# A change to a kernel

A Trainium2 kernel in raw Bass. Each change is traced through the code before it is run; then its result is given, and at the end why.

## The inputs

The reference program's inputs, by name, type and shape:

~~~text
x: float32 [4, 512, 128]
ctx_1024: float32 [4, 32, 128]
mask_BxSxS2_bf1: bool [4, 512, 32]
mask_BxS2_bf1: bool [4, 32]
mask_BxS2_ff1: float32 [4, 32]
L0_xattn_qkv_w: float32 [384, 128]
L0_xattn_qkv_b: float32 [384]
L0_xattn_sa_out_w: float32 [128, 128]
L0_xattn_sa_out_b: float32 [128]
L0_xattn_in_proj_w: float32 [384, 128]
L0_xattn_in_proj_b: float32 [384]
L0_xattn_mha_out_w: float32 [128, 128]
L0_xattn_mha_out_b: float32 [128]
L0_xattn_lin1_w: float32 [512, 128]
L0_xattn_lin1_b: float32 [512]
L0_xattn_lin2_w: float32 [128, 512]
L0_xattn_lin2_b: float32 [128]
L0_xattn_ln1_g: float32 [128]
L0_xattn_ln1_b: float32 [128]
L0_xattn_ln2_g: float32 [128]
L0_xattn_ln2_b: float32 [128]
L0_xattn_ln3_g: float32 [128]
L0_xattn_ln3_b: float32 [128]
L0_ffn_w_switch: float32 [128, 8]
L0_ffn_b_switch: float32 [8]
L0_ffn_w1: float32 [8, 128, 512]
L0_ffn_b1: float32 [8, 512]
L0_ffn_w2: float32 [8, 512, 128]
L0_ffn_b2: float32 [8, 128]
L1_xattn_Wq: float32 [128, 128]
L1_xattn_Wkv: float32 [128, 256]
L1_xattn_Wo: float32 [128, 128]
L1_ffn_slot_query: float32 [1, 16, 128]
L1_ffn_d_Wq: float32 [128, 128]
L1_ffn_d_Wk: float32 [128, 128]
L1_ffn_d_Wv: float32 [128, 128]
L1_ffn_d_Wo: float32 [128, 128]
L1_ffn_d_bq: float32 [128]
L1_ffn_d_bk: float32 [128]
L1_ffn_d_bv: float32 [128]
L1_ffn_d_bo: float32 [128]
L1_ffn_c_Wq: float32 [128, 128]
L1_ffn_c_Wk: float32 [128, 128]
L1_ffn_c_Wv: float32 [128, 128]
L1_ffn_c_Wo: float32 [128, 128]
L1_ffn_c_bq: float32 [128]
L1_ffn_c_bk: float32 [128]
L1_ffn_c_bv: float32 [128]
L1_ffn_c_bo: float32 [128]
L1_ffn_e_ln_g: float32 [16, 128]
L1_ffn_e_ln_b: float32 [16, 128]
L1_ffn_e_W1: float32 [16, 128, 512]
L1_ffn_e_b1: float32 [16, 512]
L1_ffn_e_Wg: float32 [16, 128, 512]
L1_ffn_e_bg: float32 [16, 512]
L1_ffn_e_W2: float32 [16, 512, 128]
L1_ffn_e_b2: float32 [16, 128]
L2_xattn_Wq: float32 [64, 128]
L2_xattn_Wk: float32 [64, 128]
L2_xattn_Wv: float32 [64, 128]
L2_xattn_Wout: float32 [128, 64]
L2_ffn_w_g: float32 [128, 8]
L2_ffn_c_fc: float32 [8, 128, 512]
L2_ffn_c_proj: float32 [8, 512, 128]
L3_xattn_wq: float32 [128, 128]
L3_xattn_bq: float32 [128]
L3_xattn_wk: float32 [128, 128]
L3_xattn_bk: float32 [128]
L3_xattn_wv: float32 [128, 128]
L3_xattn_bv: float32 [128]
L3_xattn_wo: float32 [128, 128]
L3_xattn_bo: float32 [128]
L3_ffn_router_w: float32 [8, 128]
L3_ffn_w1: float32 [8, 128, 256]
L3_ffn_b1: float32 [8, 256]
L3_ffn_w2: float32 [8, 256, 128]
L3_ffn_b2: float32 [8, 128]
~~~

## The kernel

This version passes the check below. Parts that the changes do not touch are left out, as marked.

~~~python
from contextlib import ExitStack
import numpy as np
import concourse.bass as bass
from concourse import mybir
ALU = mybir.AluOpType
ACT = mybir.ActivationFunctionType
AX = mybir.AxisListType
F32 = mybir.dt.float32
BF16 = mybir.dt.bfloat16
F32R = mybir.dt.float32r
U8 = mybir.dt.uint8
U32 = mybir.dt.uint32
P = 128
B = 4
# ... lines 15 to 17 left out
C = S // P
# ... lines 19 to 27 left out
ATT = {
    "L0": dict(H=8, nk=NK, dh=16, scale=16 ** -0.5),
    "L1": dict(H=2, nk=NK, dh=64, scale=64 ** -0.5),
    "CB": dict(H=16, nk=SLOTS, dh=8, scale=8 ** -0.5),
    "L2": dict(H=1, nk=NK, dh=64, scale=64 ** -0.5),
    "L3": dict(H=16, nk=NK, dh=8, scale=8 ** -0.5),
# ... lines 34 to 44 left out
def attention(n):
    a = ATT[n]
    return ([("score", n, u) for u in range(a["nu"])] + [("maxima", n)]
            + [("prob", n, g) for g in range(0, a["G"], a["at_once"])] + [("mix", n)])
def folded(n):
    return [("fscore", n), ("fsoft", n), ("turn", "soft", ATT[n]["H"], None, None), ("fout", n)]
def banks_used(q):
    return ATT[q[1]]["at_once"] if q[0] == "prob" else 1 if q[0] == "up" else 0
SEQ0 = [("stats", None, "x"), ("scale", "xn"), ("fuse",), ("turn", "xn", D, None, None), ("keys",), ("out", "L0so"),
        ("stats", "out", "r"), ("scale", "xn"), ("turn", "xn", D, "1", "mo"), ("heads",), ("project", "L0q"),
        *attention("L0"),
        ("out", "L0o"),
        ("stats", "out", "r"), ("scale", "xn"), ("turn", "xn", D, "2", "l2"), *[("up", f) for f in range(4)], ("down",),
        ("stats", "out", "r"), ("scale", "x3"), ("gain",), ("stats", "x3", "x"), ("scale", "xn"),
        ("turn", "xn", D, None, None), ("router", "wr0"),
        ("choose", "m0"), ("count", "m0"), ("place", "m0"), ("invert",)]
SEQ1 = [("stats", "m0", "x"), ("scale", "xn"), ("turn", "xn", D, None, None), *folded("L1"),
        ("stats", "out2", "x"), ("scale", "xn"), ("turn", "xn", D, None, "CB"), ("project", "Dk"), ("values",),
        ("dscore", 0), ("dscore", 1), ("dturn", 0), ("dturn", 1), ("daverage",)]
SEQ2 = [("project", "CBq"), *attention("CB"), ("out", "CBo"),
        ("stats", "out", "x"), ("scale", "xn"), ("turn", "xn", D, None, None), *folded("L2"),
        ("stats", "out2", "x"), ("scale", "xs"), ("turn", "xs", D, None, None), ("router", "wr2"),
        ("choose", "m2"), ("count", "m2"), ("place", "m2")]
SEQ3 = [("stats", "m2", "x"), ("scale", "xn"), ("turn", "xn", D, None, "L3"), ("project", "L3q"), *attention("L3"),
# ... lines 69 to 75 stand in the diff
WHOLE_TURN = sum(q[0] == "turn" for q in SEQ0 + SEQ1 + SEQ2) - 1
LAST_TURN = sum(q[0] == "turn" for q in SEQ0 + SEQ1 + SEQ2 + SEQ3) - 1
TURNS_TO_SLOTS = sum(q[0] == "turn" for q in SEQ0 + SEQ1)
# ... lines 79 to 99 left out
CONSTS = [("ident", 128), ("tri", 128), ("ones", 128), ("first", 8), ("pair", 2 * B * C), ("base2", 8), ("tokid", 16), ("pos", 5), ("chunk", C), ("parity", 2)]
# ... lines 101 to 127 left out
def constants():
# ... lines 129 to 131 left out
    out[:, slice(*CON_AT["tri"])] = p[:, None] <= p[None, :]
    out[:, slice(*CON_AT["ones"])] = 1.0
# ... lines 134 to 155 left out
def build(nc, ins, out):
    ctx = ExitStack()
    with ctx:
# ... lines 159 to 249 left out
        tri = sb("tri", [P, P], BF16)
        ones = sb("ones", [P, P], BF16)
# ... lines 252 to 295 left out
        res_d = {"m0": nc.dram_tensor("res0", (B * S, D), F32, kind="Internal").ap(),
                 "m2": nc.dram_tensor("res2", (2 * B * S, D), F32, kind="Internal").ap()}
        ps = [ctx.enter_context(nc.psum_tensor(f"ps{i}", [P, 512], F32)) for i in range(8)]
# ... lines 299 to 320 left out
        back = tile_sems("back")
# ... lines 322 to 324 left out
        var_ready, rstd_ready = tile_sems("var_ready"), tile_sems("rstd_ready")
# ... lines 326 to 344 left out
        x_high, x_low, low_ready = sem("x_high"), sem("x_low"), sem("low_ready")
# ... lines 346 to 356 left out
        def K(name):
            return con[:, slice(*CON_AT[name])]
        ident = K("ident")
        def bc(ap, shape, axes):
            for i in axes:
                ap = ap.unsqueeze(i)
            return ap.to_broadcast(shape)
        units0 = {"m0": 0, "whole": 4 * E, "m2": 4 * E + C * B}
        done0 = {"m0": 0, "whole": E, "m2": E + B}
# ... lines 366 to 379 left out
        PLACED = {"m0": dict(cap=CAP0, eg=2, ranks=1, whole=0), "m2": dict(cap=CAP2, eg=1, ranks=2, whole=1)}
# ... lines 381 to 399 left out
        def stores(name, experts):
            before = 0 if name == "m0" else 16 * PLACED["m0"]["nb"] * E // 2
            return before + 16 * PLACED[name]["nb"] * experts
        @block.sync
        def _(sp):
# ... lines 405 to 412 left out
            moe_load(sp, "m0", moe_w, 512, ld_m0)
            sp.wait_ge(zeroed, 1)
            for name, a in PLACED.items():
                nb = E * a["nb"]
                if name == "m2":
                    sp.dma_start(tok_d[name].rearrange("(p b) d -> p b d", b=nb), bc(zero[:, :], [P, nb, D + 1], [1])).then_inc(cleared, 16)
                nb = a["ranks"] * B * C
                sp.dma_start(res_d[name].rearrange("(p b) d -> p b d", b=nb), bc(zero[:, 0:D], [P, nb, D], [1])).then_inc(cleared, 16)
# ... lines 421 to 443 left out
            def placed_traffic(name, k):
                a = PLACED[name]
                g0 = PLACED["m0"]["groups"]
# ... lines 447 to 456 left out
                for t in range(B):
                    for q in range(a["ranks"]):
                        rows = slice(q * B * S + t * S, q * B * S + (t + 1) * S)
                        sp.dma_start(yg[:, q, C * t:C * t + C, :], res_d[name][rows, :].rearrange("(c p) d -> p c d", p=P)).then_inc(back[t], 16)
# ... lines 461 to 463 left out
            placed_traffic("m0", 0)
# ... lines 465 to 478 left out
                sp.dma_start(out[t].rearrange("(c p) d -> p c d", p=P), x[:, C * t:C * t + C, :]).then_inc(stored, 16)
            sp.wait_ge(stored, 16 * B)
# ... lines 481 to 488 stand in the diff
            def turn(src, width, affine, fold):
                k = n["turn"]
# ... lines 491 to 497 stand in the diff
                    if k == 0 and t == 0:
                        pe.wait_ge(ld_c, 16)
# ... lines 500 to 507 left out
            def project(name):
                k = n["turn"] - 1
                n["proj"] += 1
                w = wq[name]
                width = w.shape[1]
                def stage(t):
                    pe.wait_ge(xT_ready, 4 * k + t + 1)
                    mm(ps[2 * t + 1][0:width, :], w, xT[:, t, :], start=True, stop=True).then_inc(proj_mm, 1)
                return stage
            def out_tokens(name):
                w = wout[name]
                width = w.shape[0]
                k = n["turn"] - 1
# ... lines 521 to 526 stand in the diff
                    if name == "L0so":
                        pe.wait_ge(fused, 1)
                    for c in range(C):
                        last = mm(ps[2 * t + 1][:, cols(c)], xT[0:width, t, cols(c)], w, start=True, stop=True)
                    last.then_inc(out_mm, 1)
                return stage
            def up(f):
                k, blk = n["turn"] - 1, n["blk"]
                n["blk"] += 1
                def stage(t):
                    if f == 0:
                        pe.wait_ge(xT_ready, 4 * k + t + 1)
                        pe.wait_ge(ld_w2, 32)
                    if f >= 2:
                        pe.wait_ge(blk_sb[t], blk - 1)
                    mm(ps[2 * t + 1 - f % 2][:, :], W("L0l1")[:, cols(f)], xT[:, t, :], start=True, stop=True).then_inc(blk_mm[t], 1)
                return stage
            def down():
                blk = n["blk"]
                def stage(t):
                    pe.wait_ge(blk_sb[t], blk)
                    for c in range(C):
                        for f in range(4):
                            last = mm(ps[2 * t + 1][:, cols(c)], big[:, f, t, cols(c)], W("L0l2")[:, cols(f)], start=f == 0, stop=f == 3)
                    last.then_inc(out_mm, 1)
                return stage
            def score(name, u):
                a = ATT[name]
                R, H, cpu, PD = (a[i] for i in ("R", "H", "cpu", "PD"))
                proj, smax, n_att = n["proj"] - 1, n["smax"], n["att"]
                n["smax"] += 1
                def stage(t):
                    if u == 0:
                        pe.wait_ge(kr_ready, KV[name] + 1)
                        pe.wait_ge(proj_ready, 4 * proj + t + 1)
# ... lines 562 to 564 left out
                    if u >= 2:
                        pe.wait_ge(s_max[t], smax - 1)
                    for i in range(cpu):
                        o = ps[2 * t + u % 2][:, i * R:(i + 1) * R]
                        if name == "L3":
                            mm(o, row0_r[:, :].to_broadcast([P, P]), bc(m3r[:, t, :], [P, H, NK], [1]), start=True, stop=False)
# ... lines 571 to 573 left out
            def maxima(name):
                H, smax = ATT[name]["H"], n["smax"]
                def stage(t):
                    pe.wait_ge(s_max[t], smax)
                    for c in range(C):
                        last = nc.tensor.transpose(ps[2 * t][0:H, cols(c)], mx[:, C * t + c, 0:H], ident)
                    last.then_inc(m_turned, 1)
                n["att"] += 1
                return stage
            def prob(name, g0):
                a = ATT[name]
                RB, H, PD, m = (a[i] for i in ("RB", "H", "PD", "at_once"))
                att, blk = n["att"] - 1, n["blk"]
                n["blk"] += m
                rows = PD // a["G"]
                def stage(t):
                    if g0 == 0:
                        pe.wait_ge(mT_ready, 4 * att + t + 1)
                        pe.wait_ge(negs, 2)
                    else:
                        pe.wait_ge(blk_sb[t], blk)
# ... lines 595 to 602 left out
            def mix(name):
                a = ATT[name]
                hb, dh = a["hb"], a["dh"]
                blk = n["blk"]
                n["mix"] += 1
                group = lambda j: 32 * j // (hb * dh)
                mine = lambda j: K(name + "_of")[:, 32 * j % (hb * dh):32 * j % (hb * dh) + 32]
                def stage(t):
                    pe.wait_ge(kv_ready, KV[name] + 1)
                    pe.wait_ge(blk_sb[t], blk)
# ... lines 613 to 621 left out
            def fscore(name):
                k, R = n["turn"] - 1, ATT[name]["R"]
                n["smax"] += 1
                def stage(t):
                    pe.wait_ge(xT_ready, 4 * k + t + 1)
                    pe.wait_ge(f_sb, 3)
                    for q in range(C):
                        c = 2 * (q % 2) + q // 2 if name == "L1" else q
                        last = mm(ps[2 * t + 1][:, R * q:R * (q + 1)], xT[:, t, cols(c)], KF[name][:, t, :], start=True, stop=True)
                    last.then_inc(s_mm[t], 1)
                return stage
            def fsoft(name):
                n["after_average"] = 1
            def fout(name):
                k = n["turn"] - 1
# ... lines 637 to 646 left out
            def router(name):
                k = n["turn"] - 1
                def stage(t):
                    pe.wait_ge(xT_ready, 4 * k + t + 1)
                    for c in range(C):
                        last = mm(ps[2 * t + 1][:, c * E:(c + 1) * E], xT[:, t, cols(c)], wr[name], start=True, stop=True)
                    last.then_inc(lg_mm, 1)
                return stage
            def values():
                k = n["turn"] - 1
                def stage(t):
                    pe.wait_ge(xT_ready, 4 * k + t + 1)
                    for c in range(C):
                        last = mm(ps[2 * t][:, cols(c)], xT[:, t, cols(c)], W("Dv"), start=True, stop=True)
                    last.then_inc(dv_mm, 1)
                return stage
            def dscore(g):
                proj = n["proj"] - 1
                def stage(t):
                    if g == 0:
                        pe.wait_ge(proj_ready, 4 * proj + t + 1)
                    else:
                        pe.wait_ge(dv_sb, t + 1)
                    mm(ps[2 * t + 1 - g][:, :], qblk[:, 8 * g:8 * g + 8, :].rearrange("p h s -> p (h s)"), qT[:, t, :],
                       start=True, stop=True).then_inc(blk_mm[t], 1)
                n["blk"] += 1
                return stage
            def dturn(g):
                def stage(t):
                    pe.wait_ge(dnorm[t], g + 1)
                    for c in range(C):
                        last = nc.tensor.transpose(ps[2 * t + 1 - g][:, cols(c)], big[:, g, t, cols(c)], ident)
                    last.then_inc(dp_mm[t], 1)
                return stage
            def daverage():
                def stage(t):
                    pe.wait_ge(dp_sb[t], 2)
                    o = ps[2 * t][:, 0:2 * P]
                    for c in range(C):
                        last = mm(o, r[:, C * t + c, :], probs_T(t, c), start=c == 0, stop=c == C - 1)
                    last.then_inc(da_mm, 1)
                return stage
            def scale(where):
                n["normed"] += 1
# ... lines 691 to 696 stand in the diff
                    o = ps[2 * t][:, 0:C * E]
                    mm(o, tri[:, :], oh[:, C * t:C * t + C, :].rearrange("p a b -> p (a b)"), start=True, stop=False)
                    for c in range(C * t + C - 1):
                        later = min(C, C * t + C - 1 - c)
                        last = mm(o[:, (C - later) * E:], ones[:, :], bc(oh[:, c, :], [P, later, E], [1]),
                                  start=False, stop=c == C * t + C - 2)
                    last.then_inc(cum_mm, 1)
# ... lines 704 to 709 stand in the diff
                        last = mm(ps[1][:, 0:2 * E], rank_hot[:, c, :], named[:, c, :, :].rearrange("p a b -> p (a b)"),
                                  start=c == 0, stop=c == B * C - 1)
                    if t == B - 1:
                        last.then_inc(inv_mm, 1)
                return stage
            def fuse():
                def stage(t):
                    if t == 0:
                        pe.wait_ge(ld_vo, 16)
                        pe.wait_ge(ld_c, 32)
                        mm(ps[7][:, 0:D], W("L0v"), W("L0so"), start=True, stop=True)
                        mm(ps[7][:, D:2 * D], V("L0bv").to_broadcast([P, P]), W("L0so"), start=True, stop=True).then_inc(fuse_mm, 1)
                return stage
            def keys():
                def stage(t):
                    if t == 0:
                        pe.wait_ge(ld_w, 16)
                        pe.wait_ge(fused, 2)
                        prepare("L0", keys_in)
# ... lines 729 to 735 stand in the diff
                pe.wait_ge(kv_rep, k + 1)
                kb_, vb_ = (6, 7) if name == "L0" else (0, 1)
# ... lines 738 to 761 left out
            def count_second():
                nb = B * C
                for c in range(nb):
                    mm(ps[2][:, 0:(nb + 1) * E], ones[:, :], bc(oh[:, c, :], [P, nb + 1, E], [1]), start=c == 0, stop=False)
                pe.wait_ge(oh_ready, 2 * B + 1)
                o = ps[2][:, E:(nb + 1) * E]
                mm(o, tri[:, :], oh[:, nb:2 * nb, :].rearrange("p a b -> p (a b)"), start=False, stop=False)
                for c in range(nb - 1):
# ... lines 770 to 778 stand in the diff
                mm(o, low, x_high_, start=False, stop=True).then_inc(h_mm, 1)
# ... lines 780 to 785 stand in the diff
                        if t >= 1:
                            pe.wait_ge(h_act, n["h"] - 3)
                        product(ps[2 + f][:, :], w1_high["m2"][:, 0, cols(f)], w1_low["m2"][:, 0, cols(f)],
# ... lines 789 to 803 left out
                    results(t, units)
                    units = nxt
            def placed(name, k, loaded, bias, prepares):
# ... lines 807 to 812 stand in the diff
                if name == "m0":
                    mm(ps[2][:, 0:SLOTS], W("Dq"), V("sqT", 0, SLOTS), start=True, stop=True).then_inc(dq_mm, 1)
                    fold_weights()
                if name == "m2":
                    whole_expert(loaded)
# ... lines 818 to 825 stand in the diff
                    pe.wait_ge(split, 8)
                def turn_group(g):
                    if name == "m2":
# ... lines 829 to 837 left out
                def hidden(i):
# ... lines 839 to 841 left out
                    if name == "m0" and i == 0:
                        pe.wait_ge(qblk_ready, 1)
                    for f in range(4):
                        if name == "m0" and i == 0 and f == 3:
# ... lines 846 to 879 left out
                if name == "m0":
                    turn_group(1)
                for i in range(a["n"]):
                    nxt = hidden(i + 1) if i + 1 < a["n"] else None
                    results(i, units)
# ... lines 885 to 892 stand in the diff
                    e, t = divmod(i, B)
                    if e == 0:
                        pe.wait_ge(x_low, t + 1)
# ... lines 896 to 910 left out
                    last.then_inc(y_mm, 1)
                units = [hidden(i) for i in range(B)]
# ... lines 913 to 918 stand in the diff
                        pe.wait_ge(y_used, t - 1)
                    mine = slice(C * E * t, C * E * (t + 1))
# ... lines 921 to 924 left out
                    if i + B < E * B:
                        units.append(hidden(i + B))
# ... lines 927 to 932 stand in the diff
                def unit(j):
                    q = j // 3
# ... lines 935 to 938 left out
                for i in range(2 * SE):
                    k, gated, j = i // 8, i // 4 % 2, i % 4
                    e = 4 * k + j
                    last = mm(ps[3 + gated][quad(j), :], hTm[:, quad(e)], unit(i), start=k == 0, stop=k == QK - 1)
                    if i == 2 * SE - 1:
# ... lines 944 to 949 stand in the diff
                last.then_inc(slot_mm, 1)
                pe.wait_ge(slot_rows, 4)
# ... lines 952 to 959 left out
                nc.tensor.transpose(ps[7][:, 0:P], orow[:, :], ident).then_inc(slot_mm, 1)
                pe.wait_ge(slot_rows, 6)
# ... lines 962 to 975 stand in the diff
        def _(act):
            A = nc.scalar.activation
            n = dict(turn=0, proj=0, blk=0, h=0, moe=0, norm=0, scale=0, smax=0, soft=0)
            def turn(src, width, affine, fold):
                k = n["turn"]
                n["turn"] += 1
                def stage(t):
                    act.wait_ge(turned, 4 * k + t + 1)
                    if affine:
                        A(xT[:, t, :], ps[2 * t][:, :], ACT.Identity, bias=V("b" + affine), scale=V("g" + affine)).then_inc(xT_ready, 1)
# ... lines 986 to 992 left out
            def project(name):
                k = n["proj"]
                n["proj"] += 1
                bias = {"L0q": "L0bq", "Dk": "Dbk", "CBq": "CBbq", "L3q": "L3bq"}.get(name)
                def stage(t):
                    act.wait_ge(proj_mm, 4 * k + t + 1)
                    A(qT[:, t, :], ps[2 * t + 1][:, :], ACT.Identity, bias=V(bias) if bias else 0.0).then_inc(proj_ready, 1)
                    if name in ("L0q", "CBq", "L3q"):
                        A(qR[:, t, :], ps[2 * t + 1][:, :], ACT.Identity,
                          bias=V(bias) if bias else 0.0).then_inc(qR_ready, 1)
                return stage
            def prob(name, g0):
                a = ATT[name]
                RB, m = a["RB"], a["at_once"]
                blk = n["blk"]
                n["blk"] += m
                def stage(t):
                    if name == "L3":
                        act.wait_ge(masks, 1)
                    bias = m3c[:, t:t + 1] if name == "L3" else 0.0
                    for g in range(g0, g0 + m):
                        act.wait_ge(blk_mm[t], blk + g - g0 + 1)
                        A(big[0:RB, g, t, :], ps[2 * t + 1 - g % 2][0:RB, :], ACT.Exp, bias=bias, scale=a["scale"]).then_inc(blk_sb[t], 1)
                return stage
            def fsoft(name):
                smax, f = n["smax"], n["soft"]
                n["soft"] += 1
                def stage(t):
                    act.wait_ge(s_max[t], smax)
                    A(soft(name, t), soft(name, t), ACT.Exp, scale=ATT[name]["scale"]).then_inc(f_exp, 1)
                return stage
            def counted(name, u=None):
                n["smax"] += 1
            def up(f):
                blk = n["blk"]
                n["blk"] += 1
                def stage(t):
                    act.wait_ge(blk_mm[t], blk + 1)
                    A(big[:, f, t, :], ps[2 * t + 1 - f % 2][:, :], ACT.Relu, bias=V("L0bl1", f)).then_inc(blk_sb[t], 1)
                return stage
            def dscore(g):
                blk = n["blk"]
                n["blk"] += 1
                def stage(t):
                    act.wait_ge(dmax[t], g + 1)
                    A(big[:, g, t, :], ps[2 * t + 1 - g][:, :], ACT.Exp, bias=dm[:, t, g:g + 1],
                      scale=ATT["CB"]["scale"], accum_out=dsum[:, t, g:g + 1]).then_inc(blk_sb[t], 1)
                return stage
            def dturn(g):
                def stage(t):
                    act.wait_ge(dp_mm[t], g + 1)
                    A(big[:, 2 + g, t, :], ps[2 * t + 1 - g][:, :], ACT.Identity).then_inc(dp_sb[t], 1)
                return stage
            def stats(added, dst):
                n["norm"] += 1
                return None
            def scale(where):
                k, norm = n["scale"], n["norm"]
                n["scale"] += 1
                src = r if norm in (2, 3, NORM_X3) else x
                dst = {"xn": xn, "xs": xs, "x3": xn}[where]
                def stage(t):
                    act.wait_ge(nm_ready, 4 * k + t + 1)
                    for c in range(C * t + C - ACT_SHARE, C * t + C):
                        last = A(dst[:, c, 0:D], src[:, c, :], ACT.Identity, bias=negmean[:, c:c + 1], scale=rstd[:, c:c + 1])
                    last.then_inc(tok_act, 1)
# ... lines 1059 to 1064 left out
                def stage(t):
                    if t == B - 1:
                        round_keys("L0")
                return stage
            make = dict(stats=stats, scale=scale, turn=turn, project=project, prob=prob, up=up, dscore=dscore, dturn=dturn, score=counted, fscore=counted, fsoft=fsoft)
# ... lines 1070 to 1122 left out
            placed("m0", 0, ACT.Relu, "m0b1")
# ... lines 1124 to 1138 left out
        def _(dve):
            v = nc.vector
            n = dict(chain=0, out=0, smax=0, att=0, lg=0, norm=0, fold=0, two=0, mix=0, soft=0)
# ... lines 1142 to 1148 left out
            def stats(added, dst):
                n["norm"] += 1
                fold, out_k = n["fold"], n["out"]
                if added in ("out", "out2"):
                    n["out"] += 1
                d = r if dst == "r" else x
                def stage(t):
# ... lines 1156 to 1158 left out
                    if added == "out":
                        dve.wait_ge(out_mm, 4 * out_k + t + 1)
                        bank = ps[2 * t + 1]
                        if out_k == 0 and t == 0:
                            dve.wait_ge(fused, 2)
                        before = d[:, tt, :] if out_k else bc(ROW("so_b"), [P, C, D], [1])
                        link(v.tensor_tensor(d[:, tt, :], before, bank[:, :].rearrange("p (c d) -> p c d", c=C), ALU.add))
                    elif added == "out2":
# ... lines 1167 to 1171 left out
                    elif added == "x3":
# ... lines 1173 to 1175 left out
                    elif added:
                        fetched(added, t)
# ... lines 1178 to 1184 left out
                    i.then_inc(var_ready[t], 1)
                return stage
            def scale(where):
                k = n["norm"]
                src = r if (where == "xn" and k in (2, 3)) or where == "x3" else x
                dst = {"xn": xn, "xs": xs, "x3": xn}[where]
                def stage(t):
                    dve.wait_ge(rstd_ready[t], k)
                    for c in range(C - ACT_SHARE):
                        i = v.tensor_scalar(dst[:, C * t + c, 0:D], src[:, C * t + c, :], mv[:, C * t + c, 0:1],
# ... lines 1195 to 1198 left out
                    if where == "xs":
                        i = v.tensor_copy(xs[:, chunks(t), D], K("tokid")[:, chunks(t)])
                    i.then_inc(tok_ready, 1)
                return stage
            def turn(src, width, affine, fold):
# ... lines 1204 to 1206 left out
            def score(name, u):
                a = ATT[name]
                R, H, cpu = (a[i] for i in ("R", "H", "cpu"))
                n["smax"] += 1
                smax = n["smax"]
                def stage(t):
                    dve.wait_ge(s_mm[t], smax)
                    c0 = C * t + u * cpu
                    src = ps[2 * t + u % 2][:, 0:cpu * R].rearrange("p (c h k) -> p c h k", c=cpu, h=H)
                    v.tensor_reduce(mx[:, c0:c0 + cpu, 0:H], src, AX.X, ALU.max).then_inc(s_max[t], 1)
                return stage
            def maxima(name):
                H, att = ATT[name]["H"], n["att"]
                n["att"] += 1
                def stage(t):
                    dve.wait_ge(m_turned, 4 * att + t + 1)
                    v.tensor_copy(mT[0:H, t, :], ps[2 * t][0:H, :]).then_inc(mT_ready, 1)
                return stage
            def fscore(name):
                n["smax"] += 1
                smax, H = n["smax"], ATT[name]["H"]
                def stage(t):
                    dve.wait_ge(s_mm[t], smax)
                    s_ = ps[2 * t + 1][:, 0:C * ATT[name]["R"]].rearrange("p (c h k) -> p c h k", c=C, h=H)
                    mask = bc(madd_t[:, t, :, :], [P, C, H, NK], [2]) if name == "L1" else bc(madd2[:, t, :], [P, C, H, NK], [1, 1])
                    top = mx[:, chunks(t), 0:H]
                    link(v.tensor_tensor(soft(name, t), s_, mask, ALU.add))
                    link(v.tensor_reduce(top, soft(name, t), AX.X, ALU.max))
                    v.tensor_tensor(soft(name, t), soft(name, t), bc(top, [P, C, H, NK], [3]), ALU.subtract).then_inc(s_max[t], 1)
                return stage
            def fsoft(name):
                f, H = n["soft"], ATT[name]["H"]
                n["soft"] += 1
                def stage(t):
                    dve.wait_ge(f_exp, 4 * f + t + 1)
                    total = rs[:, chunks(t), 0:H]
                    link(v.tensor_reduce(total, soft(name, t), AX.X, ALU.add))
                    link(v.reciprocal(total, total))
                    v.tensor_tensor(soft(name, t), soft(name, t), bc(total, [P, C, H, NK], [3]), ALU.mult).then_inc(tok_ready, 1)
                return stage
            def mix(name):
                att, k = n["att"] - 1, n["mix"]
                n["mix"] += 1
                def stage(t):
                    dve.wait_ge(z_mm, 4 * k + t + 1)
                    if 4 * k + t:
                        dve.wait_ge(mixed, 4 * k + t)
                    link(v.reciprocal(rz[:, :], ps[2 * t + 1][:, :]))
                    dve.wait_ge(av_mm, 4 * att + t + 1)
                    v.tensor_tensor(xT[:, t, :], ps[2 * t][:, :], rz[:, :], ALU.mult).then_inc(mixed, 1)
                return stage
            def router(name):
                k = n["lg"]
                n["lg"] += 1
                def stage(t):
                    dve.wait_ge(lg_mm, 4 * k + t + 1)
                    s_ = ps[2 * t + 1][:, 0:C * E].rearrange("p (c e) -> p c e", e=E)
                    if name == "wr0":
                        link(v.tensor_tensor(lg[:, chunks(t), :], s_, bc(ROW("sw_b"), [P, C, E], [1]), ALU.add))
                    else:
                        link(v.tensor_copy(lg[:, chunks(t), :], s_))
                return stage
            def values():
                def stage(t):
                    dve.wait_ge(dv_mm, t + 1)
                    v.tensor_copy(r[:, chunks(t), :], ps[2 * t][:, :].rearrange("p (c d) -> p c d", c=C)).then_inc(dv_sb, 1)
                return stage
            def dscore(g):
                blk = dblk0 + g
                def stage(t):
                    dve.wait_ge(blk_mm[t], blk + 1)
                    link(v.tensor_reduce(dm[:, t, g:g + 1], ps[2 * t + 1 - g][:, :], AX.X, ALU.max))
                    v.tensor_scalar(dm[:, t, g:g + 1], dm[:, t, g:g + 1], -ATT["CB"]["scale"], None, ALU.mult).then_inc(dmax[t], 1)
# ... lines 1280 to 1282 left out
                def stage(t):
                    dve.wait_ge(blk_sb[t], dblk0 + g + 1)
                    link(v.reciprocal(drs[:, t, g:g + 1], dsum[:, t, g:g + 1]))
                    v.tensor_scalar(big[:, g, t, :], big[:, g, t, :], drs[:, t, g:g + 1], None, ALU.mult).then_inc(dnorm[t], 1)
                return stage
            def daverage():
                def stage(t):
# ... lines 1290 to 1292 left out
                    link(v.tensor_tensor(pair[:, :, :], ps[2 * t][:, 0:2 * P].rearrange("p (h s) -> p h s", h=SE),
                                         bc(K("CB_dim"), [P, SE, SLOTS], [2]), ALU.mult))
# ... lines 1295 to 1298 left out
            def first_largest(src, dst, kk):
                m = kk.stop - kk.start
                link(v.tensor_reduce(gm[:, kk], src, AX.X, ALU.max))
                link(v.tensor_tensor(gt[:, kk, :], src, bc(gm[:, kk], [P, m, E], [2]), ALU.is_equal))
                link(v.tensor_tensor(gt[:, kk, :], gt[:, kk, :], bc(K("first"), [P, m, E], [1]), ALU.mult))
                link(v.tensor_reduce(gs[:, kk], gt[:, kk, :], AX.X, ALU.max))
                v.tensor_tensor(dst, gt[:, kk, :], bc(gs[:, kk], [P, m, E], [2]), ALU.is_equal).then_inc(oh_ready, 1)
            def places(counted, kk, capacity, base):
# ... lines 1307 to 1310 left out
                link(v.tensor_tensor(g, counted, bc(K(base), [P, m, E], [1]), ALU.add))
# ... lines 1312 to 1315 left out
                def stage(t):
                    first_largest(lg[:, chunks(t), :], oh[:, chunks(t), :], chunks(t))
                return stage
            def place(name):
                k = 0 if name == "m0" else 1
                def stage(t):
# ... lines 1322 to 1330 left out
                    v.tensor_tensor(rank_hot[:, chunks(t), :], bc(ranks, [P, C, P], [1]), bc(rank[:, chunks(t)], [P, C, P], [2]),
# ... lines 1332 to 1341 left out
            def prepared(name):
# ... lines 1343 to 1359 left out
                if b:
                    v.tensor_tensor(o, i_, bc(ROW(b)[0:RB, :], [RB, B, PD], [1]), ALU.add).then_inc(v_sb, 1)
# ... lines 1362 to 1364 left out
                def stage(t):
                    if t == 0:
                        dve.wait_ge(fuse_mm, 1)
                        v.tensor_tensor(W("L0v"), ps[7][:, 0:D], ident, ALU.add).then_inc(fused, 1)
                        dve.wait_ge(ld_r0, 16)
                        v.tensor_tensor(ROW("so_b"), ROW("so_b"), ps[7][:, D:2 * D], ALU.add).then_inc(fused, 1)
                return stage
            def keys():
# ... lines 1373 to 1378 stand in the diff
                def stage(t):
                    if t == B - 1:
# ... lines 1381 to 1388 stand in the diff
            def fold_keys():
                dve.wait_ge(f_mm, 1)
# ... lines 1391 to 1394 left out
                for c in range(2):
                    v.tensor_tensor(vf_t["L1"][:, :, c, :, :], bc(part(1, P), [P, B, 2, NK], [2]),
                                    bc(K("L1_dim"), [P, B, 2, NK], [1, 3]), ALU.mult)
                v.tensor_copy(vf_t["L2"], bc(part(3, 64), [64, B, C, NK], [2])).then_inc(f_sb, 1)
# ... lines 1399 to 1403 left out
            def folded_values():
                dve.wait_ge(f_mm, 3)
                v.tensor_copy(VF["L1"][:, :, :], ps[3][:, :].rearrange("p (b d) -> p b d", b=B))
                for c in range(2):
                    i = v.tensor_scalar(VF["L2"][:, :, D * c:D * c + D], ps[4][:, :].rearrange("p (b d) -> p b d", b=B),
                                        K("parity")[:, c:c + 1], None, ALU.mult)
                i.then_inc(f_sb, 1)
            def slot_queries():
                dve.wait_ge(dq_mm, 1)
                link(v.tensor_scalar(dqT[:, :], ps[2][:, 0:SLOTS], V("Dbq"), None, ALU.add))
                v.tensor_tensor(qblk[:, :, :], bc(dqT[:, :], [P, SE, SLOTS], [1]), bc(K("CB_dim"), [P, SE, SLOTS], [2]),
                                ALU.mult).then_inc(qblk_ready, 1)
            def set_masks():
# ... lines 1417 to 1423 left out
                v.tensor_scalar(m3r[:, :, :], mask3[:, :, :], -1.0, 1e4 / ATT["L3"]["scale"], ALU.add, ALU.mult).then_inc(masks, 1)
            def second_largest():
                v.scalar_tensor_tensor(out=lg2[:, :, :], in0=oh[:, 0:nb, :], scalar=-BIG, in1=lg[:, :, :],
                                       op0=ALU.mult, op1=ALU.add)
                v.tensor_tensor(ga[:, :, :], lg[:, :, :], bc(gm[:, :], [P, nb, E], [2]), ALU.subtract).then_inc(gate_e, 1)
# ... lines 1429 to 1437 left out
            def evacuate(name, k):
                a = PLACED[name]
                nb_, gb_, eg = a["nb"], a["gb"], a["eg"]
                g0 = 0 if name == "m0" else PLACED["m0"]["groups"]
                def group(g):
# ... lines 1443 to 1454 left out
                    if name == "m2":
                        number = xg[:, g % 2, 0:gb_ * (D + 1)].rearrange("p (b d) -> p b d", d=D + 1)[:, :, D]
                        at = 40 + (a["whole"] + g) * gb_
                        link(v.tensor_scalar(dest_f[:, g % 2, :], K("pos"), first_n[:, g + 1:g + 2], float(B * S), ALU.is_ge, ALU.mult))
# ... lines 1459 to 1462 left out
                for i_ in range(a["n"]):
# ... lines 1464 to 1471 left out
                    if name == "m0":
# ... lines 1473 to 1482 left out
            def fetched(name, t):
                ranks = PLACED[name]["ranks"]
                dve.wait_ge(back[t], 16 * (1 if name == "m0" else 3))
# ... lines 1486 to 1512 left out
            evacuate("m0", 0)
# ... lines 1514 to 1562 left out
            link(v.tensor_tensor(lg2[:, :, :], lg2[:, :, :], bc(gs[:, :], [P, nb, E], [2]), ALU.mult))
# ... lines 1564 to 1575 left out
            v.tensor_tensor(b2_blocks, bc(b2m3[:, :], [P, C, D], [1]), bc(K("chunk"), [P, C, D], [2]), ALU.mult)
# ... lines 1577 to 1587 left out
            link(v.tensor_tensor(ga[:, :, :], ga[:, :, :], bc(gs[:, :], [P, nb, E], [2]), ALU.mult))
# ... lines 1589 to 1592 left out
            v.tensor_tensor(gate[:, :, :], lg2[:, :, :], bc(gs[:, :], [P, nb, E], [2]), ALU.mult).then_inc(gate_ready, 1)
# ... lines 1594 to 1597 left out
        def _(pool):
            g_ = nc.gpsimd
            heads_in = keys_in.rearrange("p (b k) -> p b k", b=B)
            n = dict(norm=0, chain=0, turn=0, scale=0)
# ... lines 1602 to 1610 left out
            def stats(added, dst):
                n["norm"] += 1
                k = n["norm"]
                def stage(t):
                    pool.wait_ge(var_ready[t], k)
# ... lines 1616 to 1624 left out
            def turn(src, width, affine, fold):
                k = n["turn"]
                n["turn"] += 1
                normed = n["scale"] - 1
                if not fold:
                    return None
                def stage(t):
                    pool.wait_ge(tok_ready, 4 * k + t + 1)
                    pool.wait_ge(tok_act, 4 * normed + t + 1)
                    tt = slice(C * t, C * t + C)
                    over = lambda ap: bc(ap, [P, C, D], [1])
# ... lines 1636 to 1646 left out
            def scale(where):
                n["scale"] += 1
            def gain():
                k = n["scale"] - 1
                def stage(t):
                    pool.wait_ge(x3_dve, t + 1)
                    pool.wait_ge(tok_act, 4 * k + t + 1)
                    tt = slice(C * t, C * t + C)
                    g_.tensor_tensor(xn[:, tt, :], xn[:, tt, :], bc(ROW("g3"), [P, C, D], [1]), ALU.mult).then_inc(x3_gain, 1)
                return stage
            def up(f):
# ... lines 1658 to 1661 left out
                def stage(t):
                    tt = slice(C * t, C * t + C)
                    g_.tensor_tensor(x[:, tt, :], x[:, tt, :], bc(ROW("b3"), [P, C, D], [1]), ALU.add).then_inc(b3_in, 1)
                return stage
            def maxima(name):
                if name not in ("CB", "L3"):
                    return None
                mix, w, width, loaded = ("m2", moe_w, 512, ld_m2) if name == "CB" else ("m3", w3, 256, ld_m3)
                def stage(t):
                    if t == 0:
                        pool.wait_ge(loaded, 32 * E)
                    for e in (2 * t, 2 * t + 1):
                        link(g_.tensor_copy(w1_high[mix][:, e, :], w[:, e, 0:width]))
                        g_.tensor_tensor(w1_low[mix][:, e, :], w[:, e, 0:width], w1_high[mix][:, e, :].bitcast(F32),
                                         ALU.subtract).then_inc(split, 1)
                return stage
            def router(name):
                if name != "wr3":
                    return None
                def stage(t):
                    pool.wait_ge(x_high, B + t + 1)
                    g_.tensor_tensor(xnR[:, t, :], xT[:, t, :], qTR[:, t, :].bitcast(F32), ALU.subtract).then_inc(x_low, 1)
                return stage
            def choose(name):
                def stage(t):
                    pool.wait_ge(oh_ready, t + 1)
                    tt = slice(C * t, C * t + C)
                    g_.tensor_tensor(named[:, tt, :, :], bc(oh[:, tt, :], [P, C, 2, E], [2]),
                                     bc(K("pair")[:, 2 * C * t:2 * C * t + 2 * C].rearrange("p (c j) -> p c j", j=2), [P, C, 2, E], [3]),
                                     ALU.mult).then_inc(named_ready, 1)
                return stage if name == "m0" else None
# ... lines 1693 to 1705 left out
            def place(name):
                k = 0 if name == "m0" else 1
                if name == "m0":
                    return None
                def stage(t):
                    if t == 0:
                        pool.wait_ge(cleared, 48)
                    pool.wait_ge(idx_ready, 4 * k + t + 1)
                    for c in range(C * t, C * t + C):
                        send(name, c)
                return stage
            def repeat(name, keys):
# ... lines 1718 to 1721 left out
                g_.tensor_copy(rep[:, :, 0:a["RB"]].rearrange("p b (h k) -> p b h k", h=a["hb"]),
                               bc(keys, [P, B, a["hb"], a["nk"]], [2])).then_inc(kv_rep, 1)
            def keys_by_heads(name):
# ... lines 1725 to 1728 left out
                for b in range(B):
                    i = g_.tensor_tensor(KB[name][0:PD, b, :].rearrange("p (h k) -> p h k", h=H),
                                     bc(kts[0:PD, b * nk:(b + 1) * nk], [PD, H, nk], [1]),
                                     bc(K(name + "_dim")[0:PD, :], [PD, H, nk], [2]), ALU.mult)
                i.then_inc(kb_ready, 1)
            def values_by_heads(name):
# ... lines 1735 to 1738 left out
                sel = K(name + "_sel")[0:RB, :]
                over = lambda ap: ap.rearrange("p b (g h d) -> p (b g) h d", h=a["hb"], d=dh)
                i = g_.tensor_tensor(over(VB[name]), over(vr[:, :, :]), bc(sel, [P, B * G, a["hb"], dh], [1, 3]), ALU.mult)
# ... lines 1742 to 1750 left out
                def stage(t):
                    if t == 0:
                        by_heads("L0")
                return stage
            make = dict(keys=keys, heads=heads, project=project, gain=gain, choose=choose, place=place, stats=stats, scale=scale, turn=turn, up=up, maxima=maxima, router=router)
# ... lines 1756 to 1773 left out
            deliver("m0", 0)
# ... lines 1775 to 1793 left out
def kernel(**inputs):
# ... lines 1795 to 1833 left out
    given = {
        "x": i["x"], "con": constants(), "neg": head_signs(),
        "sq": np.concatenate([squares[k] for k, _ in SQUARES], axis=1), "wout2": T(i["L2_xattn_Wout"]),
        "col": np.concatenate([columns[k] for k, _ in COLUMNS], axis=1),
# ... lines 1838 to 1858 left out
~~~

## The check

Each version is built for the chip and then run in the instruction-level simulator with its race detector on. The run must end, and the outputs must be finite and agree with the reference within bounds. A version can fail by a data race, a semaphore race, a deadlock, NaN or inf, wrong values, a read of memory that it has not written, or a refusal by the build. The simulator fills memory that was never written with NaN and refuses most reads of bytes that still belong to an earlier tile.

## Change 1, to the kernel above

~~~diff
--- before.py
+++ after.py
@@ -69,7 +69,9 @@
         ("out", "L3o"), ("stats", "out", "x"), ("scale", "xn"), ("turn", "xn", D, None, None), ("router", "wr3")]
 NORM_X3 = 4
 ACT_SHARE = 2
-BUSY = 14
+FILL_TAIL = 18
+FILL_TURN = {1: (6, 4, 4, 0), 2: (0, 5, 2, 0), 3: (36, 8, 0, 0), 4: (20, 7, 5, 0), 6: (5, 3, 0, 0),
+             7: (0, 5, 0, 0), 9: (6, 4, 0, 0), 10: (34, 12, 4, 4), 11: (0, 5, 0, 0)}
 SENT = 16 * (2 * B * C + 2)
 ROW_TURN = sum(q[0] == "turn" for q in SEQ0) - 1
 ROW_SCALE = sum(q[0] == "scale" for q in SEQ0) - 1
@@ -481,8 +483,13 @@
         @block.tensor
         def _(pe):
             mm = nc.tensor.matmul
-            n = dict(turn=0, proj=0, smax=0, att=0, blk=0, g=0, h=0, normed=0, after_average=0, mix=0)
+            n = dict(turn=0, proj=0, smax=0, att=0, blk=0, g=0, h=0, normed=0, after_average=0, mix=0, stats=0)
             source = {"xn": xn, "xs": xs}
+            def keep_busy(bank, times):
+                for _ in range(times):
+                    mm(bank[:, :], ones[:, :], bc(tri[:, :], [P, C, P], [1]), start=True, stop=True)
+            def stats(added, dst):
+                n["stats"] += 1
             wq = {"L0q": W("L0q"), "Dk": W("Dk"), "CBq": W("CBq"), "L3q": W("L3q")}
             wout = {"L0so": W("L0v"), "L0o": W("L0o"), "CBo": W("CBo"), "L3o": W("L3o")}
             wr = {k: W(k) for k in ("wr0", "wr2", "wr3")}
@@ -491,7 +498,12 @@
                 n["turn"] += 1
                 normed = None if n["after_average"] else n["normed"] - 1
                 n["after_average"] = 0
-                def stage(t):
+                k_stats = n["stats"]
+                def stage(t):
+                    if k in FILL_TURN and FILL_TURN[k][t]:
+                        if k in (6, 9):
+                            pe.wait_ge(var_ready[t], k_stats)
+                        keep_busy(ps[2 * t], FILL_TURN[k][t])
                     pe.wait_ge(tok_ready, 4 * k + t + 1)
                     if normed is not None:
                         pe.wait_ge(tok_act, 4 * normed + t + 1)
@@ -521,6 +533,8 @@
                 mixed_k = n["mix"] - 1
                 def stage(t):
                     if name in ("L0o", "CBo", "L3o"):
+                        if t == B - 1:
+                            keep_busy(ps[0], FILL_TAIL)
                         pe.wait_ge(mixed, 4 * mixed_k + t + 1)
                     else:
                         pe.wait_ge(xT_ready, 4 * k + t + 1)
@@ -691,6 +705,7 @@
             def count(name):
                 k = 0 if name == "m0" else 1
                 def stage(t):
+                    keep_busy(ps[2 * t], 3)
                     pe.wait_ge(oh_ready, 4 * k + t + 1)
                     if name == "m0" and t == 0:
                         mm(ps[0][:, cols(1)], ones[:, :], tri[:, :], start=True, stop=True)
@@ -704,6 +719,8 @@
                 return stage
             def invert():
                 def stage(t):
+                    if t:
+                        keep_busy(ps[2 * t + 1], 2)
                     pe.wait_ge(idx_ready, t + 1)
                     pe.wait_ge(named_ready, t + 1)
                     for c in range(C * t, C * t + C):
@@ -729,7 +746,7 @@
                 return stage
             make = dict(turn=turn, project=project, fuse=fuse, keys=keys, out=out_tokens, up=up, down=down, score=score, maxima=maxima, prob=prob,
                         mix=mix, fscore=fscore, fsoft=fsoft, fout=fout, router=router, values=values, dscore=dscore, dturn=dturn,
-                        daverage=daverage, count=count, invert=invert, scale=scale)
+                        daverage=daverage, count=count, invert=invert, scale=scale, stats=stats)
             def prepare(name, keys):
                 a = ATT[name]
                 k = KV[name]
@@ -770,9 +787,6 @@
                     last = mm(o[:, (c + 1) * E:], ones[:, :], bc(oh[:, nb + c, :], [P, nb - 1 - c, E], [1]),
                               start=False, stop=c == nb - 2)
                 last.then_inc(cum_mm, 1)
-            def keep_busy(bank, times):
-                for _ in range(times):
-                    mm(bank[:, :], ones[:, :], bc(tri[:, :], [P, C, P], [1]), start=True, stop=True)
             def product(o, high, low, x_high_, x_low_):
                 mm(o, high, x_high_, start=True, stop=False)
                 mm(o, high, x_low_, start=False, stop=False)
@@ -780,6 +794,7 @@
             def whole_expert(loaded):
                 pe.wait_ge(loaded, 32 * E)
                 pe.wait_ge(split, 8)
+                keep_busy(ps[6], 9)
                 def hidden(t):
                     pe.wait_ge(low_ready, t + 1)
                     for f in range(4):
@@ -807,6 +822,7 @@
                 a = PLACED[name]
                 nb, gb, eg, N = a["nb"], a["gb"], a["eg"], a["N"]
                 if name == "m2":
+                    keep_busy(ps[7], 6)
                     pe.wait_ge(idx_ready, 2 * B)
                     count_second()
                     pe.wait_ge(idx_ready, 2 * B + 1)
@@ -818,8 +834,9 @@
                 for att in prepares:
                     prepare(att, keys_in)
                 if name == "m2":
+                    keep_busy(ps[7], 20)
                     pe.wait_ge(sent, SENT)
-                    keep_busy(ps[7], BUSY // 2 + 2)
+                    keep_busy(ps[7], 15)
                 g0, h0 = n["g"], n["h"]
                 pe.wait_ge(loaded, 32 * E)
                 if name == "m2":
@@ -885,8 +902,11 @@
                     units = nxt
                 if name == "m0":
                     fold_values()
+                keep_busy(ps[2], FILL_TAIL if name == "m0" else 2 * FILL_TAIL)
             def mixture(w, F, loaded, bias):
                 FC = F // P
+                pe.wait_ge(x_low, 1)
+                keep_busy(ps[0], 8)
                 pe.wait_ge(oh_ready, 2 * B + 2)
                 pe.wait_ge(split, 16)
                 def hidden(i):
@@ -913,6 +933,7 @@
                 pe.wait_ge(gate_ready, 1)
                 nc.tensor.transpose(ps[6][:, 0:P], gate[:, :, :].rearrange("p a b -> p (a b)"), ident).then_inc(gT_mm, 1)
                 pe.wait_ge(loaded, 32 * E)
+                keep_busy(ps[7], 3)
                 pe.wait_ge(gT_sb, 1)
                 for t in range(B):
                     if t >= 2:
@@ -927,6 +948,7 @@
             def slot_experts():
                 pe.wait_ge(att_ready, B)
                 mm(ps[0][:, 0:D], attT[:, :], W("Do"), start=True, stop=True).then_inc(slot_mm, 1)
+                keep_busy(ps[2], 12)
                 pe.wait_ge(slot_rows, 1)
                 nc.tensor.transpose(ps[1][:, 0:P], hrow, ident).then_inc(slot_mm, 1)
                 pe.wait_ge(slot_rows, 2)
@@ -944,6 +966,7 @@
                         last.then_inc(slot_mm, 1)
                     elif i % 3 == 2:
                         last.then_inc(ey_use, 1)
+                keep_busy(ps[2], 10)
                 pe.wait_ge(slot_rows, 3)
                 for f in range(4):
                     last = nc.tensor.transpose(ps[6][:, cols(f)], uu[:, cols(f)], ident)
@@ -962,14 +985,10 @@
                 prepare("CB", oT[:, :, :].rearrange("p b s -> p (b s)"))
             wavefront(make, SEQ0)
             placed("m0", 0, ld_m0, b2m0, [])
-            pe.wait_ge(back[0], 16)
-            keep_busy(ps[2], BUSY)
             wavefront(make, SEQ1)
             slot_experts()
             wavefront(make, SEQ2)
             placed("m2", 1, ld_m2, None, ["L3"])
-            pe.wait_ge(back[0], 16 * 3)
-            keep_busy(ps[2], BUSY)
             wavefront(make, SEQ3)
             mixture(w3, 256, ld_m3, b2_blocks)
         @block.scalar
@@ -1373,6 +1392,8 @@
                 def stage(t):
                     if t == 0:
                         dve.wait_ge(ld_r, 32)
+                        v.tensor_copy(tri[:, :], K("tri"))
+                        v.tensor_copy(ones[:, :], K("ones"))
                         prepared("L0")
                 return stage
             def heads():
@@ -1381,8 +1402,6 @@
                         v.memset(neg[:, :].bitcast(F32), 0.0).then_inc(negs, 1)
                         dve.wait_ge(negs, 1)
                         v.tensor_copy(neg[0:16, :], neg_in).then_inc(negs, 1)
-                        v.tensor_copy(tri[:, :], K("tri"))
-                        v.tensor_copy(ones[:, :], K("ones"))
                 return stage
             make = dict(choose=choose, place=place, stats=stats, scale=scale, turn=turn, score=score, maxima=maxima, fscore=fscore, fsoft=fsoft, router=router,
                         values=values, dscore=dscore, dturn=dturn, daverage=daverage, mix=mix, fuse=fuse, keys=keys, heads=heads)
~~~

### Trace

1. The diff, in order.
 - `BUSY` goes; `FILL_TAIL` = 18 and the `FILL_TURN` table arrive.
 - PE gains `keep_busy` at its top, `n["stats"]` and a `stats` maker.
 - `turn` fills `ps[2*t]` before `tok_ready`. Turns 6 and 9 first wait on `var_ready[t]`.
 - `out_tokens` at t = 3 fills `ps[0]` before `mixed`.
 - `count` fills `ps[2*t]`; `invert` fills `ps[2*t+1]` for t > 0; `make` gets `stats`.
 - `whole_expert` fills `ps[6]`; `placed` fills `ps[7]` three times for m2 and `ps[2]` at its end.
 - `mixture` adds `x_low` >= 1 and fills `ps[0]`, later `ps[7]`; `slot_experts` fills `ps[2]` twice.
 - Two PE waits on `back[0]` and their fills go.
 - DVE copies `tri` and `ones` in `keys` instead of `heads`.

2. Operands. `mm(bank[:, :], ones[:, :], bc(tri[:, :], [P, C, P], [1]), start=True, stop=True)` streams C*P = 4*128 = 512 columns into 512 fp32 words, one 2 KiB bank. Both inputs are bf16 in SBUF. The same expression stood before. No memory is added. Every fill has `start=True`, which by the Trainium skill's PSUM page clears the whole bank's written bits, so no group may be open in that bank.

3. Turn numbers. SEQ0 has turns 0 to 3; SEQ1 has 4, soft 5 and 6; SEQ2 has 7, soft 8 and 9; SEQ3 has 10 and 11. The fills hit 1, 2, 3, 4, 6, 7, 9, 10 and 11.

4. Are `tri` and `ones` written before turn 1's first fill? DVE's copies now stand after `ld_r` and before `prepared("L0")`. Their source `con` is loaded: PE waited `ld_c` 32 before `fuse_mm`, and DVE waited `fuse_mm` in `fuse`. For PE, `keys` writes banks `kb_, vb_ = (6, 7)`, and DVE reads them inside `prepared`, after the copies. Turn 0 at t = 3 writes `ps[6]` again. If it follows `keys` on PE, that overwrite needs an ordering with DVE's read, and that ordering also covers the earlier copies. Most of `prepare` and the body of `wavefront` are left out. What is printed supports the order without proving it.

5. Turn 1, fills (6, 4, 4, 0). Banks 0, 2 and 4 last held turn 0's transpose, which ACT reads for `xT_ready`; PE waits `xT_ready` 4k+t+1 in `out_tokens`. Bank 6, the key bank of L0, gets no fill. The DVE read in `stats` is of `ps[2*t+1]`. No overlap.

6. Turn 2, (0, 5, 2, 0). Banks 2 and 4 held `mix` output, read by DVE before `.then_inc(mixed, 1)`, and `out_tokens(t)` waited `mixed` for that t. Turn 7's bank 2 and turn 11's bank 2 follow the same chain.

7. The tail fill: could `keep_busy(ps[0], FILL_TAIL)` at t = 3 wipe a live transpose of t = 0? On a one-step skew, `out` at t = 3 shares its step with `turn` at t = 0, as `out, stats, scale, turn` are three places apart. Were t = 0 issued first, the fills would overwrite `ps[0]` while ACT reads it. Were t = 3 issued first, `ps[0]` holds only the mixture that DVE finished before `mixed`, already waited for at t = 0. The order inside a step is left out. The table gives a hint: turns 2, 7 and 11, exactly the three after a tail fill, have 0 at t = 0, which fits the tail standing immediately before that turn. This stays the main open item.

8. Turn 3, (36, 8, 0, 0). `up` 1 and 3 used `ps[2*t]`; ACT reads them before `blk_sb[t]`, and `down` waits `pe.wait_ge(blk_sb[t], blk)` for all four. Closed for banks 0 and 2.

9. Turns 6 and 9: does the wait match? PE counts `stats` as each entry is made, as Pool does with `n["norm"]`. For turn 6 the stats before it are three with x or out plus x3's in SEQ0 (five in all: x, out, out, out, x3), then m0 and out2, so `k_stats` = 7. DVE increments `var_ready[t]` once per stats, so the seventh comes after its read of the `fout` bank. Turn 9: CB's out, then out2 make 9. The wait is met by a DVE stage needing only `fout`, which PE issued earlier. No cycle.

10. `count`: bank 2t last held turn 3 or turn 9, and `router(t)` waited `xT_ready`. At m0, t = 0 the fill precedes the real writes into `ps[0]`; later fills go to 2, 4 and 6, so the totals in bank 0 survive. `invert`: banks 3, 5 and 7 held router logits, copied before `oh_ready`, which `count` waited for; its own group lives in `ps[1]` and is untouched since t = 0 has no fill.

11. `placed` m2: at its first fill `ps[7]` held wr2's logits for t = 3, drained before `oh_ready` 8. `ps[6]` in `whole_expert` held t = 3's cumulative counts, drained before `idx_ready` 2*B, which PE waited for first. `prepare("L3")` uses banks 0 and 1.

12. End of `placed`: `ps[2]` is a hidden bank, read by ACT. The last `results` needs all hidden parts from ACT, though its lines are left out. `fold_values` is drained from `ps[3]` and `ps[4]`. Turn 4's t = 2 fill hits `ps[4]`, but PE has passed `tok_ready` 17 and 18 by then if `folded_values` precedes those scales on DVE; its call is left out. Turns 4 and 10 at t = 0 fill `ps[0]` with no new wait; which banks the groups and results use is left out.

13. Removed waits. DVE still waits `back[t]` in `fetched` before using the rows, so PE lost no data dependency: its next transpose waits `tok_ready`.

14. `slot_experts`: `ps[2]` held `daverage`'s t = 1 output, and `att_ready` B is waited first. The second fill comes after the gated products in banks 3 and 4. `mixture`: `ps[0]` held turn 11; router waited `xT_ready`, and `x_low` 1 follows `x_high`, both from stages already issued. `ps[7]` held wr3's logits, drained before `oh_ready` 2B+2.

15. Weighing. Nothing printed fails on every schedule. A pass is expected, with a PSUM race as the alternative. The riskiest access is the tail fill of `ps[0]`, closed by `pe.wait_ge(mixed, 4 * mixed_k + t + 1)` at t = 0 provided t = 3 is issued ahead of the next turn. Behind it come the `ps[0]` fills of turns 4 and 10.

Verdict before the run: it passes the check (chance of passing: 66 in 100).

### Result

The version passed the check. It also gave the right result on a Trainium2 chip.

## Why change 1 passed

A near version read memory that it had not written, or went out of bounds:

~~~text
RuntimeError: Attempt to read data for sbuf tensor ones (id: 67) accessed memory that's uninitialized
~~~

From that version to this one:

~~~diff
--- before.py
+++ after.py
@@ -71,6 +71,6 @@
 ACT_SHARE = 2
 FILL_TAIL = 18
-FILL_TURN = {1: (6, 4, 4, 0), 2: (0, 5, 2, 0), 3: (30, 8, 0, 0), 4: (20, 7, 5, 0), 6: (5, 3, 0, 0),
-             7: (2, 5, 0, 0), 9: (6, 4, 0, 0), 10: (28, 12, 10, 4), 11: (0, 5, 0, 0)}
+FILL_TURN = {1: (6, 4, 4, 0), 2: (0, 5, 2, 0), 3: (36, 8, 0, 0), 4: (20, 7, 5, 0), 6: (5, 3, 0, 0),
+             7: (0, 5, 0, 0), 9: (6, 4, 0, 0), 10: (34, 12, 4, 4), 11: (0, 5, 0, 0)}
 SENT = 16 * (2 * B * C + 2)
 ROW_TURN = sum(q[0] == "turn" for q in SEQ0) - 1
@@ -502,5 +502,5 @@
                 def stage(t):
                     if k in FILL_TURN and FILL_TURN[k][t]:
-                        if k != 3:
+                        if k in (6, 9):
                             pe.wait_ge(var_ready[t], k_stats)
                         keep_busy(ps[2 * t], FILL_TURN[k][t])
@@ -1393,4 +1393,6 @@
                     if t == 0:
                         dve.wait_ge(ld_r, 32)
+                        v.tensor_copy(tri[:, :], K("tri"))
+                        v.tensor_copy(ones[:, :], K("ones"))
                         prepared("L0")
                 return stage
@@ -1401,6 +1403,4 @@
                         dve.wait_ge(negs, 1)
                         v.tensor_copy(neg[0:16, :], neg_in).then_inc(negs, 1)
-                        v.tensor_copy(tri[:, :], K("tri"))
-                        v.tensor_copy(ones[:, :], K("ones"))
                 return stage
             make = dict(choose=choose, place=place, stats=stats, scale=scale, turn=turn, score=score, maxima=maxima, fscore=fscore, fsoft=fsoft, router=router,
~~~

The easiest break is the first read of `ones` and `tri`. Turn 1 at t = 0 calls `keep_busy(ps[2 * t], FILL_TURN[k][t])` with 6 trips, the first use of either buffer as a matmul operand. In SEQ0, `("keys",)` stands before that turn and `("heads",)` after it.

The near version left `v.tensor_copy(ones[:, :], K("ones"))` in `heads`, under `if t == B - 1`. The DVE fills the buffers there only at t = 3, a later maker than the turn whose fill reads them. Its run stopped with "sbuf tensor ones ... uninitialized". The message names the buffer, not the matmul; turn 1's first fill is the likely reader.

Here both copies stand in `keys` at t = 0, after `dve.wait_ge(ld_r, 32)` and before `prepared("L0")`. PE's turn 0 at t = 3 rewrites `ps[6]`, the bank holding L0's keys, so it must follow the DVE's read there, and the copies precede that read. Most of `prepare`, the body of `prepared` and `wavefront` are left out, so this chain is likely rather than shown; the race-checked run and the chip run both passed.

The deciding rule, that bytes must be written before they are read, comes from the check and the message.

The trace in hindsight. Step 4 met the decisive place: who writes `tri` and `ones` before turn 1's first fill. It named the moved copies and the `ps[6]` reuse, but never compared the old place in `heads`, and step 15 ranked the tail fill of `ps[0]` as riskiest instead.

Step 9 is false in a count: "three with x or out plus x3's in SEQ0". There are four before x3 (`None`, then `out` three times), five in all, so its 7 and 9 stand.

Steps 4, 7 and 12 rested on left-out lines; step 9 also took the bank of `fout` from unprinted lines, step 14 cleared the `ps[7]` fill in `mixture` although the banks of the `hidden` units issued before it are left out, and step 7 used the zeros in `FILL_TURN` as a hint. The result settles the doubts about `ps[0]` and turn 4 for the checked run; it does not reveal the issue order inside a step.

To carry over. When a change makes an engine read a buffer earlier than before, such as filler matmuls on shared constants, find the first new read in sequence order and check that the write stands before it and that a wait chain joins the two engines.
